# A change to a kernel

A Trainium2 kernel in Tile. Each change is traced through the code before it is run; then its result is given, and at the end why.

## The inputs

From the reference program:

~~~python
kernel_name = 'mk_adj_resnorm_d2_adj_512_70ba11'
def setup_inputs(seed: int = 0):
    np.random.seed(seed)
    _w = jnp.asarray
    def _rec_inputs():
        import jax
        import jax.numpy as jnp
        _gk = jax.random.key(seed)
        x = -0.0005207 + 1.001 * jax.random.normal(jax.random.fold_in(_gk, 1), (64, 256, 512), jnp.float32)
        _a = jax.random.bernoulli(jax.random.fold_in(_gk, 2), 0.0625, (64, 256, 256))
        _a = jnp.logical_or(_a, jnp.eye(256, dtype=bool))
        _af = _a.astype(jnp.float32)
        adj = _af
        _nm = jnp.ones((64, 256), dtype=bool)
        nodemask = _nm
        return x, adj, nodemask
    x, adj, nodemask = _rec_inputs()
    def _L0_gnn_setup():
        import jax, jax.numpy as jnp
        import numpy as np
        N = 4096
        F_IN = 512
        UNITS = 64
        HEADS = 8
        NEG_BIG = -10000000000.0
        key = jax.random.key(seed)
        ks = jax.random.split(key, 7)
        X = jax.random.normal(ks[0], (1, N, F_IN), dtype=jnp.float32)
        A = (jax.random.uniform(ks[1], (1, N, N)) < 0.008).astype(jnp.float32)
        A = jnp.maximum(A, jnp.eye(N, dtype=jnp.float32)[None])
        glorot = lambda k, shp: jax.random.uniform(k, shp, jnp.float32, -1.0, 1.0) * jnp.sqrt(6.0 / (shp[-2] + shp[-1]))
        W = glorot(ks[2], (HEADS, F_IN, UNITS))
        b = jnp.zeros((HEADS, UNITS), dtype=jnp.float32)
        a_self = glorot(ks[3], (HEADS, UNITS, 1))[..., 0]
        a_neigh = glorot(ks[4], (HEADS, UNITS, 1))[..., 0]
        return {'X': X, 'A': A, 'W': W, 'b': b, 'a_self': a_self, 'a_neigh': a_neigh}
    _L0_gnn_all = _L0_gnn_setup()
    _L0_gnn_in = {k: v for k, v in _L0_gnn_all.items() if k in ('W', 'b', 'a_self', 'a_neigh', )}
    del _L0_gnn_all
    def _L1_gnn_setup():
        import jax, jax.numpy as jnp
        import numpy as np
        HEADS = 8
        DIM_HEAD = 64
        LA = 0.33
        LD = 0.33
        LG = 0.33
        key = jax.random.key(seed)
        ks = jax.random.split(key, 6)
        B, N, D = (4, 1024, 512)
        inner = HEADS * DIM_HEAD
        x = jax.random.normal(ks[0], (B, N, D), jnp.float32)
        mask = jax.random.uniform(ks[1], (B, N)) < 0.9
        adjacency_mat = (jax.random.uniform(ks[2], (B, N, N)) < 0.05).astype(jnp.float32)
        distance_mat = jax.random.uniform(ks[3], (B, N, N), jnp.float32) * 5.0
        W_qkv = jax.random.normal(ks[4], (D, inner * 3), jnp.float32) * 0.02
        W_out = jax.random.normal(ks[5], (inner, D), jnp.float32) * 0.02
        b_out = jnp.zeros((D,), jnp.float32)
        return {'x': x, 'mask': mask, 'adjacency_mat': adjacency_mat, 'distance_mat': distance_mat, 'W_qkv': W_qkv, 'W_out': W_out, 'b_out': b_out}
    _L1_gnn_all = _L1_gnn_setup()
    _L1_gnn_in = {k: v for k, v in _L1_gnn_all.items() if k in ('W_qkv', 'W_out', 'b_out', )}
    del _L1_gnn_all
    return {
        "x": x,
        "adj": adj,
        "nodemask": nodemask,
        "L0_gnn_W": _L0_gnn_in["W"],
        "L0_gnn_b": _L0_gnn_in["b"],
        "L0_gnn_a_self": _L0_gnn_in["a_self"],
        "L0_gnn_a_neigh": _L0_gnn_in["a_neigh"],
        "L1_gnn_W_qkv": _L1_gnn_in["W_qkv"],
        "L1_gnn_W_out": _L1_gnn_in["W_out"],
        "L1_gnn_b_out": _L1_gnn_in["b_out"],
    }
~~~

## The kernel

This version passes the check below.

~~~python
from contextlib import ExitStack
import concourse.bass as bass
import concourse.tile as tile
from concourse import mybir
from concourse.masks import make_identity
from concourse._compat import with_exitstack
FT = mybir.dt.float32
U8 = mybir.dt.uint8
AF = mybir.ActivationFunctionType
ALU = mybir.AluOpType
AX = mybir.AxisListType
@with_exitstack
def kernel_body(
    ctx: ExitStack,
    tc: tile.TileContext,
    x: bass.AP,
    adj: bass.AP,
    nodemask: bass.AP,
    w0: bass.AP,
    b0: bass.AP,
    a_self: bass.AP,
    a_neigh: bass.AP,
    w_qkv: bass.AP,
    w_out: bass.AP,
    b_out: bass.AP,
    out: bass.AP,
):
    nc = tc.nc
    P = 128
    NB, N, F = x.shape
    H, _, U = w0.shape
    T = N // P
    C = F // P
    HG = H // 2
    UA = U + 1
    NEG = 1e10
    HIDE = 2.0**100
    TINY = 1e-30
    LA = 0.33
    L_BOTH = 0.33
    EPS = 1e-5
    consts = ctx.enter_context(tc.tile_pool(name="consts", bufs=1))
    io = ctx.enter_context(tc.tile_pool(name="io", bufs=3))
    work = ctx.enter_context(tc.tile_pool(name="work", bufs=2))
    small = ctx.enter_context(tc.tile_pool(name="small", bufs=4))
    dram = ctx.enter_context(
        tc.tile_pool(name="dram", bufs=3, space=bass.MemoryType.DRAM)
    )
    psum = ctx.enter_context(
        tc.tile_pool(name="psum", bufs=2, space=bass.MemoryType.PSUM)
    )
    def ps_tile(shape, name):
        return psum.tile(shape, FT, tag="mm", name=name, bufs=4)
    matmul = nc.tensor.matmul
    def transpose(dst, src):
        nc.tensor.transpose(dst, src, ident[: src.shape[0], : src.shape[0]])
    traced, last = set(), {}
    def in_order():
        new = []
        for ins in reversed(nc.cur_bb.bb.instructions):
            if ins.name in traced:
                break
            traced.add(ins.name)
            new.append(ins)
        for ins in reversed(new):
            if ins.engine == mybir.EngineType.SP:
                continue
            if ins.engine in last:
                tc.add_manual_dep(
                    ins,
                    last[ins.engine],
                    mybir.DependencyInfo(
                        mybir.DependencyClass.NoSync, mybir.DependencyReason.DATA
                    ),
                    reason="order of the source",
                )
            last[ins.engine] = ins.name
    X, ADJ, MROW = {}, {}, {}
    def load(b):
        X[b] = io.tile([P, T, F], FT, tag="x", name=f"x_{b}", bufs=3)
        nc.sync.dma_start(X[b], x[b].rearrange("(t p) f -> p t f", p=P))
        ADJ[b] = io.tile([P, T, N], FT, tag="adj", name=f"adj_{b}", bufs=3)
        nc.sync.dma_start(ADJ[b], adj[b].rearrange("(t p) n -> p t n", p=P))
        MROW[b] = io.tile([P, N], U8, tag="mask", name=f"mask_{b}", bufs=4)
        nc.sync.dma_start(MROW[b], nodemask[b].partition_broadcast(P))
    load(0)
    w0_sb = consts.tile([P, C, H, U], FT, name="w0_sb")
    for c in range(C):
        nc.sync.dma_start(
            w0_sb[:, c], w0[:, c * P : (c + 1) * P, :].rearrange("h p u -> p h u")
        )
    mask_sb = io.tile([NB, N], U8, tag="mask", name="mask_sb", bufs=4)
    nc.sync.dma_start(mask_sb, nodemask)
    b0_bc = consts.tile([P, F], FT, name="b0_bc")
    nc.scalar.dma_start(b0_bc, b0.rearrange("h u -> (h u)").partition_broadcast(P))
    bo_bc = consts.tile([P, F], FT, name="bo_bc")
    nc.scalar.dma_start(bo_bc, b_out.partition_broadcast(P))
    wqkv_sb = consts.tile([P, C, 3, H, U], FT, name="wqkv_sb")
    for c in range(C):
        for s in range(3):
            nc.scalar.dma_start(
                wqkv_sb[:, c, s],
                w_qkv[c * P : (c + 1) * P, :].rearrange(
                    "p (h s u) -> p s h u", s=3, u=U
                )[:, s],
            )
    wo_sb = consts.tile([P, C, F], FT, name="wo_sb")
    nc.scalar.dma_start(wo_sb, w_out.rearrange("(c p) f -> p c f", p=P))
    ident = consts.tile([P, P], FT, name="ident")
    make_identity(nc, ident)
    eps = consts.tile([P, 1], FT, name="eps")
    nc.vector.memset(eps, EPS)
    neg = consts.tile([P, 1], FT, name="neg")
    nc.vector.memset(neg, -NEG)
    ones = consts.tile([P, P // 4], FT, name="ones")
    nc.vector.memset(ones, 1.0 / LA)
    mhalf = consts.tile([P, T], FT, name="mhalf")
    nc.vector.memset(mhalf, -0.5)
    wa = consts.tile([P, C, 2, H], FT, name="wa")
    for s, a in enumerate((a_self, a_neigh)):
        a_bc = work.tile([P, H, U], FT, tag="oT", name=f"a_bc_{s}", bufs=1)
        nc.sync.dma_start(
            a_bc.rearrange("p h u -> p (h u)"),
            a.rearrange("h u -> (h u)").partition_broadcast(P),
        )
        for c in range(C):
            prod = work.tile([P, H, U], FT, tag="o", name=f"prod_{c}_{s}", bufs=1)
            nc.vector.tensor_mul(prod, w0_sb[:, c], a_bc)
            nc.vector.tensor_reduce(wa[:, c, s], prod, AX.X, ALU.add)
    for c in range(C):
        nc.vector.tensor_scalar_mul(wqkv_sb[:, c, 0], wqkv_sb[:, c, 0], U**-0.5)
    maskf = work.tile([NB, N], FT, tag="far", name="maskf", bufs=1)
    nc.vector.tensor_copy(maskf, mask_sb)
    pm = ps_tile([P, T, NB], "pm")
    for t in range(T):
        transpose(pm[:, t, :], maskf[:, t * P : (t + 1) * P])
    hide = consts.tile([P, T, NB], FT, name="hide")
    nc.vector.tensor_scalar(hide, pm, -1.0, HIDE, op0=ALU.add, op1=ALU.mult)
    m33 = consts.tile([P, T, NB], FT, name="m33")
    nc.vector.tensor_scalar_mul(m33, pm, L_BOTH)
    def transposed(src, dst, b, what):
        def one(t):
            pt = ps_tile([P, C, P], f"pt_{what}_{b}_{t}")
            for c in range(C):
                transpose(pt[:, c, :], src[:, t, c * P : (c + 1) * P])
            nc.scalar.copy(dst[:, :, t * P : (t + 1) * P], pt)
        return one
    def weighted(g, t, weights, v, b, what):
        av = ps_tile([P, HG, UA], f"av_{what}_{b}_{g}_{t}")
        for k in range(HG):
            h = g * HG + k
            for j in range(T):
                matmul(
                    av[:, k, :],
                    weights[h][:, j, t * P : (t + 1) * P],
                    v[:, j, h, :],
                    start=(j == 0),
                    stop=(j == T - 1),
                )
        return av
    def layernorm(dst, src, b, what):
        mv = small.tile([P, T, 2], FT, tag="mv", name=f"mv_{what}_{b}")
        for t in range(T):
            st = small.tile([P, 6], FT, tag="st", name=f"st_{what}_{b}_{t}")
            nc.vector.bn_stats(st, src[:, t, :])
            nc.vector.bn_aggr(mv[:, t, :], st)
        rstd = small.tile([P, T], FT, tag="rstd", name=f"rstd_{what}_{b}")
        nc.gpsimd.tensor_scalar_add(rstd, mv[:, :, 1], EPS)
        nc.gpsimd.tensor_tensor(rstd, rstd, mhalf, op=ALU.pow)
        shift = small.tile([P, T], FT, tag="shift", name=f"shift_{what}_{b}")
        nc.vector.scalar_tensor_tensor(
            shift, mv[:, :, 0], -1.0, rstd, op0=ALU.mult, op1=ALU.mult
        )
        for t in range(T):
            nc.scalar.activation(
                dst[:, t, :],
                src[:, t, :],
                AF.Identity,
                bias=shift[:, t : t + 1],
                scale=rstd[:, t : t + 1],
            )
    V0, GB, CCOL, AT, CT, MF = {}, {}, {}, {}, {}, {}
    def proj0(b):
        xT = work.tile([P, C, N], FT, tag="xT", name=f"xT_{b}")
        feat = work.tile([P, T, H, U], FT, tag="feat", name=f"feat_{b}", bufs=1)
        V0[b] = work.tile([P, T, H, UA], FT, tag="v0", name=f"v0_{b}")
        GB[b] = work.tile([P, H, N + 1], FT, tag="gb", name=f"gb_{b}", bufs=1)
        AT[b] = work.tile([P, T, N], FT, tag="at", name=f"at_{b}")
        CT[b] = work.tile([P, T, N], FT, tag="ct", name=f"ct_{b}", bufs=4)
        ecol = small.tile([P, T, 2, H], FT, tag="ecol", name=f"ecol_{b}", bufs=2)
        CCOL[b] = small.tile([P, T, H], FT, tag="ccol", name=f"ccol_{b}", bufs=2)
        wcol = small.tile([P, T, H], FT, tag="wcol", name=f"wcol_{b}", bufs=2)
        tr = transposed(X[b], xT, b, "x")
        def adjacency():
            pa = ps_tile([P, T, N], f"pa_{b}")
            for j in range(T):
                for t in range(T):
                    transpose(
                        pa[:, j, t * P : (t + 1) * P],
                        ADJ[b][:, t, j * P : (j + 1) * P],
                    )
            far = work.tile([P, T, N], FT, tag="far", name=f"far_{b}", bufs=1)
            nc.scalar.activation(far, pa, AF.Exp, scale=-1.0)
            nc.scalar.activation(AT[b], pa, AF.Exp, bias=neg, scale=NEG)
            nc.vector.tensor_add(CT[b], pa, far)
            mrow = MF[b] = small.tile([P, N], FT, tag="mf", name=f"mf_{b}", bufs=3)
            nc.gpsimd.tensor_copy(mrow, MROW[b])
            for j in range(T):
                nc.vector.scalar_tensor_tensor(
                    CT[b][:, j, :],
                    CT[b][:, j, :],
                    m33[:, j, b : b + 1],
                    mrow,
                    op0=ALU.mult,
                    op1=ALU.mult,
                )
            even = work.tile([P, N], FT, tag="far", name=f"even_{b}", bufs=1)
            nc.gpsimd.tensor_scalar(
                even, mrow, -LA / N, LA / N, op0=ALU.mult, op1=ALU.add
            )
            for j in range(T):
                nc.gpsimd.tensor_add(CT[b][:, j, :], CT[b][:, j, :], even)
        def logits():
            pe = ps_tile([P, T, 2 * H], f"pe_{b}")
            for t in range(T):
                for c in range(C):
                    matmul(
                        pe[:, t, :],
                        xT[:, c, t * P : (t + 1) * P],
                        wa[:, c].rearrange("p s h -> p (s h)"),
                        start=(c == 0),
                        stop=(c == C - 1),
                    )
            nc.vector.tensor_copy(ecol.rearrange("p t s h -> p t (s h)"), pe)
        def rows():
            pr = ps_tile([H, 2, N], f"pr_{b}")
            for s in range(2):
                for t in range(T):
                    transpose(pr[:, s, t * P : (t + 1) * P], ecol[:, t, s, :])
            grow = small.tile([H, N + 1], FT, tag="grow", name=f"grow_{b}", bufs=2)
            nb = small.tile([H, 1], FT, tag="nb", name=f"nb_{b}", bufs=2)
            nc.vector.tensor_reduce(grow[:, N : N + 1], pr[:, 1, :], AX.X, ALU.max)
            nc.vector.tensor_scalar_mul(nb, grow[:, N : N + 1], -0.8)
            nc.scalar.activation(
                grow[:, :N], pr[:, 0, :], AF.Exp, bias=nb, scale=-0.8
            )
            nc.vector.tensor_scalar(
                grow[:, :N], grow[:, :N], 1.0, TINY, op0=ALU.min, op1=ALU.max
            )
            gs = dram.tile([H, N + 1], FT, tag="gs", name=f"gs_{b}")
            nc.sync.dma_start(gs, grow)
            nc.sync.dma_start(
                GB[b].rearrange("p h n -> p (h n)"),
                gs.rearrange("h n -> (h n)").partition_broadcast(P),
            )
        def columns():
            nd = small.tile([P, T, H], FT, tag="nd", name=f"nd_{b}", bufs=2)
            nc.vector.tensor_sub(
                nd,
                ecol[:, :, 1, :],
                GB[b][:, :, N].unsqueeze(1).to_broadcast([P, T, H]),
            )
            nc.scalar.activation(CCOL[b], nd, AF.Exp, scale=0.8)
            nc.scalar.activation(wcol, nd, AF.Exp, scale=0.2)
        def features(t):
            pf = ps_tile([P, F], f"pf_{b}_{t}")
            for c in range(C):
                matmul(
                    pf,
                    xT[:, c, t * P : (t + 1) * P],
                    w0_sb[:, c].rearrange("p h u -> p (h u)"),
                    start=(c == 0),
                    stop=(c == C - 1),
                )
            nc.scalar.copy(feat[:, t].rearrange("p h u -> p (h u)"), pf)
        def scaled(t):
            nc.gpsimd.tensor_mul(
                V0[b][:, t, :, :U],
                feat[:, t],
                wcol[:, t, :].unsqueeze(2).to_broadcast([P, H, U]),
            )
            nc.gpsimd.tensor_copy(V0[b][:, t, :, U], wcol[:, t, :])
        return dict(
            xT=tr,
            logits=logits,
            rows=rows,
            columns=columns,
            adjacency=adjacency,
            features=features,
            scaled=scaled,
        )
    X1 = {}
    def attend0(b):
        o = work.tile([P, T, F], FT, tag="o", name=f"o0_{b}", bufs=1)
        X1[b] = io.tile([P, T, F], FT, tag="x1", name=f"x1_{b}", bufs=3)
        pT = {}
        def weights(h):
            pT[h] = work.tile([P, T, N], FT, tag="pT", name=f"pT_{b}_{h}", bufs=8)
            for j in range(T):
                nc.vector.scalar_tensor_tensor(
                    pT[h][:, j, :],
                    GB[b][:, h, :N],
                    CCOL[b][:, j, h : h + 1],
                    AT[b][:, j, :],
                    op0=ALU.max,
                    op1=ALU.mult,
                )
        def values(g, t):
            av = weighted(g, t, pT, V0[b], b, "h0")
            rec = small.tile([P, HG], FT, tag="rec", name=f"rec0_{b}_{g}_{t}")
            nc.vector.reciprocal(rec, av[:, :, U])
            s = slice(g * HG * U, (g + 1) * HG * U)
            nc.vector.tensor_mul(
                o[:, t, s].rearrange("p (h u) -> p h u", u=U),
                av[:, :, :U],
                rec.unsqueeze(2).to_broadcast([P, HG, U]),
            )
            nc.gpsimd.tensor_add(o[:, t, s], o[:, t, s], b0_bc[:, s])
        def end():
            for t in range(T):
                nc.vector.scalar_tensor_tensor(
                    o[:, t, :], o[:, t, :], 0.0, X[b][:, t, :], op0=ALU.max, op1=ALU.add
                )
            layernorm(X1[b], o, b, "l0")
            X.pop(b)
        return dict(weights=weights, values=values, end=end)
    QK, V1 = {}, {}
    def proj1(b):
        hT = work.tile([P, C, N], FT, tag="xT", name=f"hT_{b}")
        QK[b] = work.tile([P, HG, 2, N], FT, tag="qk", name=f"qk_{b}", bufs=1)
        V1[b] = work.tile([P, T, H, U], FT, tag="v1", name=f"v1_{b}")
        tr = transposed(X1[b], hT, b, "h")
        def qk(g):
            pq = ps_tile([P, 2, N], f"pq_{b}_{g}")
            for s in range(2):
                for c in range(C):
                    matmul(
                        pq[:, s, :],
                        wqkv_sb[:, c, s, 2 * g : 2 * g + 2, :].rearrange(
                            "p h u -> p (h u)"
                        ),
                        hT[:, c, :],
                        start=(c == 0),
                        stop=(c == C - 1),
                    )
            nc.scalar.copy(QK[b][:, g], pq)
        def values(t):
            pv = ps_tile([P, F], f"pv_{b}_{t}")
            for c in range(C):
                matmul(
                    pv,
                    hT[:, c, t * P : (t + 1) * P],
                    wqkv_sb[:, c, 2].rearrange("p h u -> p (h u)"),
                    start=(c == 0),
                    stop=(c == C - 1),
                )
            nc.scalar.copy(V1[b][:, t].rearrange("p h u -> p (h u)"), pv)
        return dict(hT=tr, qk=qk, values=values)
    PROBS, REC = {}, {}
    def softmax1(b):
        PROBS[b] = [
            work.tile([P, 2, T, N], FT, tag="p", name=f"p_{b}_{g}", bufs=6)
            for g in range(HG)
        ]
        REC[b] = work.tile([P, 4, 2, N], FT, tag="rb", name=f"rb_{b}", bufs=1)
        both = {}
        def scores(g):
            pz = psum.tile([P, 2, T, N], FT, tag="sc", name=f"pz_{b}_{g}", bufs=2)
            for j in range(T):
                for r in range(2):
                    rows = slice(r * U, (r + 1) * U)
                    matmul(
                        pz[:, r, j, :],
                        QK[b][rows, g, 1, j * P : (j + 1) * P],
                        QK[b][rows, g, 0, :],
                        start=True,
                        stop=True,
                    )
            p = PROBS[b][g]
            for j in range(T):
                nc.scalar.activation(
                    p[:, :, j, :], pz[:, :, j, :], AF.Exp, bias=hide[:, j, b : b + 1]
                )
            both[g] = work.tile([P, 2, N], FT, tag="both", name=f"both_{b}_{g}", bufs=3)
            nc.vector.scalar_tensor_tensor(
                both[g], p[:, :, 0, :], TINY, p[:, :, 1, :], op0=ALU.add, op1=ALU.add
            )
        def sums(pd, g):
            for r in range(2):
                k = 2 * (g % 2) + r
                matmul(
                    pd[k * 32 : (k + 1) * 32, g // 2, :],
                    ones,
                    both[g][:, r, :],
                    start=True,
                    stop=True,
                    tile_position=(0, 32 * k),
                )
        def reciprocals():
            pd = ps_tile([P, 2, N], f"pd_{b}")
            for g in range(HG):
                sums(pd, g)
            rec = work.tile([P, 2, N], FT, tag="rec1", name=f"rec1_{b}", bufs=1)
            nc.vector.reciprocal(rec, pd)
            nc.vector.tensor_mul(
                rec, rec, MF[b].unsqueeze(1).to_broadcast([P, 2, N])
            )
            rs = dram.tile([4, 2, N], FT, tag="rs", name=f"rs_{b}")
            nc.sync.dma_start(rs, rec[0:P:32])
            nc.sync.dma_start(
                REC[b].rearrange("p k g n -> p (k g n)"),
                rs.rearrange("k g n -> (k g n)").partition_broadcast(P),
            )
        return dict(scores=scores, reciprocals=reciprocals)
    def attend1(b):
        oT = work.tile([P, C, N], FT, tag="oT", name=f"oT_{b}", bufs=1)
        av = {}
        def weights(g):
            p = PROBS[b][g]
            for r in range(2):
                k = 2 * (g % 2) + r
                nc.gpsimd.tensor_mul(
                    p[:, r],
                    p[:, r],
                    REC[b][:, k, g // 2, :].unsqueeze(1).to_broadcast([P, T, N]),
                )
                nc.vector.tensor_add(p[:, r], p[:, r], CT[b])
        def values(g):
            if g % 2 == 0:
                av[0] = ps_tile([P, 2, N], f"av1_{b}_{g}")
            for j in range(T):
                for r in range(2):
                    matmul(
                        av[0][r * U : (r + 1) * U, g % 2, :],
                        V1[b][:, j, 2 * g + r, :],
                        PROBS[b][g][:, r, j, :],
                        start=(j == 0),
                        stop=(j == T - 1),
                    )
            if g % 2 == 1:
                nc.scalar.copy(oT[:, g - 1 : g + 1, :], av[0])
        def residual():
            for t in range(T):
                nc.gpsimd.tensor_add(X1[b][:, t, :], X1[b][:, t, :], bo_bc)
        def project(t):
            po = ps_tile([P, F], f"po_{b}_{t}")
            for c in range(C):
                matmul(
                    po,
                    oT[:, c, t * P : (t + 1) * P],
                    wo_sb[:, c, :],
                    start=(c == 0),
                    stop=(c == C - 1),
                )
            nc.vector.tensor_add(X1[b][:, t, :], po, X1[b][:, t, :])
        def end():
            layernorm(X1[b], X1[b], b, "l1")
            nc.sync.dma_start(out[b].rearrange("(t p) f -> p t f", p=P), X1[b])
        return dict(
            weights=weights, residual=residual, values=values, project=project, end=end
        )
    stages = dict(
        proj0=proj0, attend0=attend0, proj1=proj1, softmax1=softmax1, attend1=attend1
    )
    S = {}
    def do(stage, b, step, *args):
        if 0 <= b < NB:
            if (stage, b) not in S:
                S[stage, b] = stages[stage](b)
            S[stage, b][step](*args)
            in_order()
    def attention0_beside_projections1(b):
        do("proj1", b - 1, "qk", 0)
        do("attend0", b, "weights", 4)
        do("attend0", b, "weights", 5)
        do("attend1", b - 2, "weights", 0)
        do("proj1", b - 1, "qk", 1)
        do("attend0", b, "weights", 6)
        do("attend0", b, "weights", 7)
        do("attend0", b, "values", 0, 0)
        do("attend1", b - 2, "weights", 1)
        do("proj1", b - 1, "qk", 2)
        do("attend0", b, "values", 0, 1)
        do("attend1", b - 2, "weights", 2)
        do("proj1", b - 1, "qk", 3)
        do("attend0", b, "values", 1, 0)
        do("attend1", b - 2, "weights", 3)
        do("proj1", b - 1, "values", 0)
        do("attend0", b, "values", 1, 1)
        do("proj0", b + 1, "xT", 0)
        do("proj0", b + 1, "xT", 1)
        do("attend0", b, "end")
        do("attend1", b - 2, "residual")
        do("proj1", b - 1, "values", 1)
    def attention1_beside_projections0(b):
        for g in range(HG):
            do("attend1", b - 2, "values", g)
        do("softmax1", b - 1, "scores", 0)
        do("softmax1", b - 1, "scores", 1)
        do("proj0", b + 1, "logits")
        do("proj0", b + 1, "features", 0)
        do("softmax1", b - 1, "scores", 2)
        do("softmax1", b - 1, "scores", 3)
        do("proj0", b + 1, "rows")
        do("attend1", b - 2, "project", 0)
        do("proj0", b + 1, "adjacency")
        do("softmax1", b - 1, "reciprocals")
        do("proj0", b + 1, "features", 1)
        do("proj1", b, "hT", 0)
        do("proj1", b, "hT", 1)
        do("proj0", b + 1, "columns")
        for t in range(T):
            do("proj0", b + 1, "scaled", t)
        do("attend1", b - 2, "project", 1)
        do("attend1", b - 2, "end")
        for h in range(HG):
            do("attend0", b + 1, "weights", h)
    if NB > 1:
        load(1)
    for b in range(-1, NB + 2):
        if 0 <= b and b + 2 < NB:
            load(b + 2)
        attention0_beside_projections1(b)
        attention1_beside_projections0(b)
_INS = [
    "x",
    "adj",
    "nodemask",
    "L0_gnn_W",
    "L0_gnn_b",
    "L0_gnn_a_self",
    "L0_gnn_a_neigh",
    "L1_gnn_W_qkv",
    "L1_gnn_W_out",
    "L1_gnn_b_out",
]
def kernel(**inputs):
    import numpy as _np
    import concourse.bacc as _bacc
    import concourse.tile as _tile
    from concourse import mybir as _mybir
    from concourse.bass_utils import run_bass_kernel_spmd as _run
    nc = _bacc.Bacc("TRN2", target_bir_lowering=False, num_devices=1)
    arrays, args = {}, []
    for name in _INS:
        a = _np.ascontiguousarray(inputs[name])
        if a.dtype == _np.bool_:
            a = a.view(_np.uint8)
        arrays[f"in_{name}_dram"] = a
        args.append(
            nc.dram_tensor(
                f"in_{name}_dram",
                a.shape,
                _mybir.dt.from_np(a.dtype),
                kind="ExternalInput",
            ).ap()
        )
    args.append(
        nc.dram_tensor(
            "out_0_dram", inputs["x"].shape, _mybir.dt.float32, kind="ExternalOutput"
        ).ap()
    )
    with _tile.TileContext(nc) as tc:
        kernel_body(tc, *args)
    r = _run(nc, [arrays], core_ids=[0])
    return r.results[0]["out_0_dram"]
~~~

## The check

Each version is built for the chip and then run in the instruction-level simulator with its race detector on. The run must end, and the outputs must be finite and agree with the reference within bounds. A version can fail by a data race, a semaphore race, a deadlock, NaN or inf, wrong values, a read of memory that it has not written, or a refusal by the build. The simulator fills memory that was never written with NaN and refuses most reads of bytes that still belong to an earlier tile. Tile gives a tile its slot at its first write; tiles of one tag take their slots in the order in which the code first writes them, while other ready work may be reordered; a deadlock over slots is found when the kernel is built.

## Change 1, to the kernel above

~~~diff
--- before.py
+++ after.py
@@ -85,27 +85,46 @@
         nc.sync.dma_start(MROW[b], nodemask[b].partition_broadcast(P))
     load(0)
     w0_sb = consts.tile([P, C, H, U], FT, name="w0_sb")
+    a_bc = [
+        work.tile([P, H, U], FT, tag=tag, name=f"a_bc_{tag}", bufs=bufs)
+        for tag, bufs in (("oT", 1), ("p", 6))
+    ]
+    mask_sb = io.tile([NB, N], U8, tag="mask", name="mask_sb", bufs=4)
     for c in range(C):
         nc.sync.dma_start(
             w0_sb[:, c], w0[:, c * P : (c + 1) * P, :].rearrange("h p u -> p h u")
         )
-    mask_sb = io.tile([NB, N], U8, tag="mask", name="mask_sb", bufs=4)
-    nc.sync.dma_start(mask_sb, nodemask)
+        if c == 0:
+            nc.sync.dma_start(mask_sb, nodemask)
+            for a, dst in zip((a_self, a_neigh), a_bc):
+                nc.sync.dma_start(
+                    dst.rearrange("p h u -> p (h u)"),
+                    a.rearrange("h u -> (h u)").partition_broadcast(P),
+                )
     b0_bc = consts.tile([P, F], FT, name="b0_bc")
-    nc.scalar.dma_start(b0_bc, b0.rearrange("h u -> (h u)").partition_broadcast(P))
-    bo_bc = consts.tile([P, F], FT, name="bo_bc")
-    nc.scalar.dma_start(bo_bc, b_out.partition_broadcast(P))
+    nc.sync.dma_start(b0_bc, b0.rearrange("h u -> (h u)").partition_broadcast(P))
+    if NB > 1:
+        load(1)
     wqkv_sb = consts.tile([P, C, 3, H, U], FT, name="wqkv_sb")
-    for c in range(C):
-        for s in range(3):
-            nc.scalar.dma_start(
+    for s in range(3):
+        for c in range(C):
+            nc.sync.dma_start(
                 wqkv_sb[:, c, s],
                 w_qkv[c * P : (c + 1) * P, :].rearrange(
                     "p (h s u) -> p s h u", s=3, u=U
                 )[:, s],
             )
+    KG = P // (N // 16)
+    rowmask = consts.tile([P, NB, 16], U8, name="rowmask")
+    for k in range(KG):
+        nc.sync.dma_start(
+            rowmask[k * P // KG : (k + 1) * P // KG],
+            nodemask.rearrange("b (n c) -> n b c", c=16),
+        )
+    bo_bc = consts.tile([P, F], FT, name="bo_bc")
+    nc.sync.dma_start(bo_bc, b_out.partition_broadcast(P))
     wo_sb = consts.tile([P, C, F], FT, name="wo_sb")
-    nc.scalar.dma_start(wo_sb, w_out.rearrange("(c p) f -> p c f", p=P))
+    nc.sync.dma_start(wo_sb, w_out.rearrange("(c p) f -> p c f", p=P))
     ident = consts.tile([P, P], FT, name="ident")
     make_identity(nc, ident)
     eps = consts.tile([P, 1], FT, name="eps")
@@ -116,19 +135,6 @@
     nc.vector.memset(ones, 1.0 / LA)
     mhalf = consts.tile([P, T], FT, name="mhalf")
     nc.vector.memset(mhalf, -0.5)
-    wa = consts.tile([P, C, 2, H], FT, name="wa")
-    for s, a in enumerate((a_self, a_neigh)):
-        a_bc = work.tile([P, H, U], FT, tag="oT", name=f"a_bc_{s}", bufs=1)
-        nc.sync.dma_start(
-            a_bc.rearrange("p h u -> p (h u)"),
-            a.rearrange("h u -> (h u)").partition_broadcast(P),
-        )
-        for c in range(C):
-            prod = work.tile([P, H, U], FT, tag="o", name=f"prod_{c}_{s}", bufs=1)
-            nc.vector.tensor_mul(prod, w0_sb[:, c], a_bc)
-            nc.vector.tensor_reduce(wa[:, c, s], prod, AX.X, ALU.add)
-    for c in range(C):
-        nc.vector.tensor_scalar_mul(wqkv_sb[:, c, 0], wqkv_sb[:, c, 0], U**-0.5)
     maskf = work.tile([NB, N], FT, tag="far", name="maskf", bufs=1)
     nc.vector.tensor_copy(maskf, mask_sb)
     pm = ps_tile([P, T, NB], "pm")
@@ -138,6 +144,15 @@
     nc.vector.tensor_scalar(hide, pm, -1.0, HIDE, op0=ALU.add, op1=ALU.mult)
     m33 = consts.tile([P, T, NB], FT, name="m33")
     nc.vector.tensor_scalar_mul(m33, pm, L_BOTH)
+    wa = consts.tile([P, C, 2, H], FT, name="wa")
+    for c in range(C):
+        for s in range(2):
+            prod = work.tile([P, H, U], FT, tag="o", name=f"prod_{c}_{s}", bufs=1)
+            nc.vector.tensor_mul(prod, w0_sb[:, c], a_bc[s])
+            nc.vector.tensor_reduce(wa[:, c, s], prod, AX.X, ALU.add)
+    def scale_q():
+        for c in range(C):
+            nc.vector.tensor_scalar_mul(wqkv_sb[:, c, 0], wqkv_sb[:, c, 0], U**-0.5)
     def transposed(src, dst, b, what):
         def one(t):
             pt = ps_tile([P, C, P], f"pt_{what}_{b}_{t}")
@@ -272,7 +287,7 @@
                     start=(c == 0),
                     stop=(c == C - 1),
                 )
-            nc.scalar.copy(feat[:, t].rearrange("p h u -> p (h u)"), pf)
+            nc.vector.tensor_add(feat[:, t].rearrange("p h u -> p (h u)"), pf, b0_bc)
         def scaled(t):
             nc.gpsimd.tensor_mul(
                 V0[b][:, t, :, :U],
@@ -315,7 +330,6 @@
                 av[:, :, :U],
                 rec.unsqueeze(2).to_broadcast([P, HG, U]),
             )
-            nc.gpsimd.tensor_add(o[:, t, s], o[:, t, s], b0_bc[:, s])
         def end():
             for t in range(T):
                 nc.vector.scalar_tensor_tensor(
@@ -396,35 +410,45 @@
                     stop=True,
                     tile_position=(0, 32 * k),
                 )
-        def reciprocals():
+        REC1 = {}
+        def row_sums():
             pd = ps_tile([P, 2, N], f"pd_{b}")
             for g in range(HG):
                 sums(pd, g)
-            rec = work.tile([P, 2, N], FT, tag="rec1", name=f"rec1_{b}", bufs=1)
-            nc.vector.reciprocal(rec, pd)
-            nc.vector.tensor_mul(
-                rec, rec, MF[b].unsqueeze(1).to_broadcast([P, 2, N])
-            )
+            den = work.tile([P, 2, N], FT, tag="den", name=f"den_{b}", bufs=1)
+            nc.scalar.copy(den, pd)
+            ds = dram.tile([4, 2, N], FT, tag="ds", name=f"ds_{b}")
+            nc.sync.dma_start(ds, den[0:P:32])
+            rec = REC1[0] = small.tile(
+                [P, 16], FT, tag="rec1", name=f"rec1_{b}", bufs=2
+            )
+            nc.sync.dma_start(rec, ds.rearrange("k g (m c) -> (k g m) c", c=16))
+        def invert():
+            rec = REC1[0]
+            nc.vector.reciprocal(rec, rec)
+            nc.vector.tensor_mul(rec, rec, rowmask[:, b])
             rs = dram.tile([4, 2, N], FT, tag="rs", name=f"rs_{b}")
-            nc.sync.dma_start(rs, rec[0:P:32])
+            nc.sync.dma_start(rs.rearrange("k g (m c) -> (k g m) c", c=16), rec)
             nc.sync.dma_start(
                 REC[b].rearrange("p k g n -> p (k g n)"),
                 rs.rearrange("k g n -> (k g n)").partition_broadcast(P),
             )
-        return dict(scores=scores, reciprocals=reciprocals)
+        return dict(scores=scores, sums=row_sums, invert=invert)
     def attend1(b):
         oT = work.tile([P, C, N], FT, tag="oT", name=f"oT_{b}", bufs=1)
         av = {}
         def weights(g):
-            p = PROBS[b][g]
-            for r in range(2):
-                k = 2 * (g % 2) + r
-                nc.gpsimd.tensor_mul(
-                    p[:, r],
-                    p[:, r],
-                    REC[b][:, k, g // 2, :].unsqueeze(1).to_broadcast([P, T, N]),
-                )
-                nc.vector.tensor_add(p[:, r], p[:, r], CT[b])
+            p, k = PROBS[b][g], 2 * (g % 2)
+            nc.vector.tensor_mul(
+                p,
+                p,
+                REC[b][:, k : k + 2, g // 2, :]
+                .unsqueeze(2)
+                .to_broadcast([P, 2, T, N]),
+            )
+            nc.vector.tensor_add(
+                p, p, CT[b].unsqueeze(1).to_broadcast([P, 2, T, N])
+            )
         def values(g):
             if g % 2 == 0:
                 av[0] = ps_tile([P, 2, N], f"av1_{b}_{g}")
@@ -469,27 +493,41 @@
                 S[stage, b] = stages[stage](b)
             S[stage, b][step](*args)
             in_order()
+    def start():
+        do("proj0", 0, "xT", 0)
+        do("proj0", 0, "xT", 1)
+        do("proj0", 0, "features", 0)
+        do("proj0", 0, "features", 1)
+        do("proj0", 0, "logits")
+        do("proj0", 0, "rows")
+        do("proj0", 0, "adjacency")
+        do("proj0", 0, "columns")
+        for t in range(T):
+            do("proj0", 0, "scaled", t)
+        for h in range(HG):
+            do("attend0", 0, "weights", h)
     def attention0_beside_projections1(b):
         do("proj1", b - 1, "qk", 0)
         do("attend0", b, "weights", 4)
         do("attend0", b, "weights", 5)
-        do("attend1", b - 2, "weights", 0)
         do("proj1", b - 1, "qk", 1)
         do("attend0", b, "weights", 6)
         do("attend0", b, "weights", 7)
         do("attend0", b, "values", 0, 0)
-        do("attend1", b - 2, "weights", 1)
+        do("softmax1", b - 2, "invert")
+        do("attend1", b - 2, "weights", 0)
         do("proj1", b - 1, "qk", 2)
         do("attend0", b, "values", 0, 1)
-        do("attend1", b - 2, "weights", 2)
+        do("attend1", b - 2, "weights", 1)
         do("proj1", b - 1, "qk", 3)
         do("attend0", b, "values", 1, 0)
-        do("attend1", b - 2, "weights", 3)
+        do("attend1", b - 2, "weights", 2)
         do("proj1", b - 1, "values", 0)
         do("attend0", b, "values", 1, 1)
         do("proj0", b + 1, "xT", 0)
         do("proj0", b + 1, "xT", 1)
         do("attend0", b, "end")
+        do("attend1", b - 2, "weights", 3)
         do("attend1", b - 2, "residual")
         do("proj1", b - 1, "values", 1)
     def attention1_beside_projections0(b):
@@ -504,8 +542,8 @@
         do("proj0", b + 1, "rows")
         do("attend1", b - 2, "project", 0)
         do("proj0", b + 1, "adjacency")
-        do("softmax1", b - 1, "reciprocals")
         do("proj0", b + 1, "features", 1)
+        do("softmax1", b - 1, "sums")
         do("proj1", b, "hT", 0)
         do("proj1", b, "hT", 1)
         do("proj0", b + 1, "columns")
@@ -515,13 +553,48 @@
         do("attend1", b - 2, "end")
         for h in range(HG):
             do("attend0", b + 1, "weights", h)
-    if NB > 1:
-        load(1)
-    for b in range(-1, NB + 2):
-        if 0 <= b and b + 2 < NB:
+    def end():
+        b = NB - 1
+        do("proj1", b, "qk", 0)
+        do("proj1", b, "qk", 1)
+        do("softmax1", b - 1, "invert")
+        do("softmax1", b, "scores", 0)
+        do("softmax1", b, "scores", 1)
+        do("attend1", b - 1, "weights", 0)
+        do("attend1", b - 1, "weights", 1)
+        do("proj1", b, "qk", 2)
+        do("proj1", b, "qk", 3)
+        do("softmax1", b, "scores", 2)
+        do("softmax1", b, "scores", 3)
+        do("proj1", b, "values", 0)
+        do("softmax1", b, "sums")
+        do("attend1", b - 1, "weights", 2)
+        do("attend1", b - 1, "weights", 3)
+        do("proj1", b, "values", 1)
+        do("attend1", b - 1, "residual")
+        do("attend1", b, "residual")
+        for g in range(HG):
+            do("attend1", b - 1, "values", g)
+        do("softmax1", b, "invert")
+        do("attend1", b, "weights", 0)
+        do("attend1", b - 1, "project", 0)
+        do("attend1", b - 1, "project", 1)
+        for g in range(HG):
+            if g > 0:
+                do("attend1", b, "weights", g)
+            do("attend1", b, "values", g)
+        do("attend1", b - 1, "end")
+        do("attend1", b, "project", 0)
+        do("attend1", b, "project", 1)
+        do("attend1", b, "end")
+    start()
+    scale_q()
+    for b in range(NB):
+        if b + 2 < NB:
             load(b + 2)
         attention0_beside_projections1(b)
         attention1_beside_projections0(b)
+    end()
 _INS = [
     "x",
     "adj",
~~~

### Trace

1. Hunks in order.
- Startup loads: `a_bc` takes tags "oT" (bufs 1) and "p" (bufs 6). All loads move to `nc.sync`, `load(1)` comes early, and `rowmask` [128,64,16] U8 is new.
- `wa` is built later, and the Q scaling becomes `scale_q()`.
- `features(t)`: the DVE adds `b0_bc` while emptying `pf`; the later GpSimd add goes.
- `reciprocals` splits into `sums` (tags "den" in work, "ds" in dram, "rec1" in small with bufs 2) and `invert` (tag "rs", `REC[b]`).
- `attend1.weights`: two DVE operations over [P,2,T,N].
- Schedule: `start()`, later `invert` and weights, `features 1` moved ahead of `sums`, new `end()` with `scores` of the last batch interleaved, loop over 0..NB-1.

2. Constants: P=128, N=256, T=2, C=4, H=8, U=64, HG=4, NB=64.

3. `rowmask`: KG = 128 // 16 = 8. Each k writes 16 partitions from `nodemask.rearrange("b (n c) -> n b c", c=16)`, shape [16,64,16]. All 128 partitions are filled, and partition q holds block q mod 16. `rec` comes from `ds` as (k g m) c, so q = 32k+16g+m and q mod 16 = m. The mask matches the block, and `rowmask[:, b]` is [128,16] against `rec` [128,16].

4. Does `den[0:P:32]` read written rows? `sums` writes partitions 32k..32k+31 for k=0..3 in both g//2 columns, so all of `pd` is written, and the ACT copy fills `den`. The DRAM trips run through dram-pool tiles, whose dependences Tile tracks.

5. Is the bias still correct? `feat` = xW+b0 is scaled by `wcol`, and column U of V0 is `wcol`. Division by that same sum returns b0 exactly once, up to rounding. `b0_bc` is loaded before `features`. One PSUM input and one SBUF input are legal on the DVE.

6. `attend1.weights`: REC[:, k:k+2, g//2, :] is [P,2,256], unsqueezed to [P,2,1,256] and broadcast over T. Row r uses k+r, as before. CT broadcasts over r. REC has one slot: `invert(b)` fills it in trip b+2, the four weights calls read it in that trip, and the next `invert` comes a trip later.

7. `start()`: weights 0..3 of batch 0 are written before the loop's 4..7, and `xT`, `features`, `logits`, `rows`, `columns` and `scaled` are in dependency order. `scale_q` precedes the first `qk`. `a_bc` slots are released once `wa` is done, before any p or oT tile.

8. The moved `features 1`: how many "mm" tiles does the trip hold? The order from scores is now
`scores 2`, `scores 3`, `rows` (pr), `project 0` (po), `adjacency` (pa), `features 1` (pf), `sums` (pd).
Tag "mm" has bufs=4. Before the change the order was pr, po, pa, pd, then pf.

9. What holds the DVE here? `both[g]` has tag "both", bufs=3, yet `scores` makes four of them before `sums` reads any. `both_3` therefore needs the slot of `both_0`, released only by the PE matmul of `sums(pd, 0)`. The DVE stands at `both_3` until PE reaches that matmul. `in_order()` chains every non-SP engine in source order, so the DVE cannot run the later reduce on `pr` first, nor can PE pull `sums` ahead.

10. Old order, trip b=2: with the DVE held, PE fills pr_3, po_0_0, pa_3, pd_1. That is exactly four slots. pe_3 and pf_3_0 have been read before `both_3`, so they are free. `sums(pd,0)` runs, `both_0` frees and the DVE resumes. The passing version closes with no slot to spare.

11. New order, trip b=0: softmax1(-1) is skipped, so nothing is held. Trip b=1: softmax1(0) runs, project(-1) is skipped, and the tiles are pr_2, pa_2, pf_2_1, pd_0: four, which fit.

12. New order, trip b=2: `attend1(0).project 0` now exists. PE fills pr_3, po_0_0, pa_3, pf_3_1. The first write of pd_1 is the fifth and needs pr_3's slot or another of the four.
- pr_3 is read by `tensor_reduce` on the DVE, after `both_1_3` in source order.
- po_0_0 is read by a DVE `tensor_add`, later still.
- pa_3 is read by ACT exps, which sit behind the `grow` exp needing `nb` from the DVE, and by a DVE add.
- pf_3_1 is read by the new DVE `tensor_add`.

None can free before `both_1_3` runs, and `both_1_3` needs the matmul into pd_1. The cycle is pd_1 slot → pr_3 reduce → `both_1_3` → sums(0) matmul → pd_1 slot.

13. Could another slot break the cycle? The `pz` tiles use tag "sc" with two buffers, separate from "mm". The `pe` and `pf_0` slots are already among the four reused. The cycle does not depend on timing.

14. `end()`: tag "p" has bufs=6. Batch 62 holds four tiles, and `scores(63,0)` and `(63,1)` take the other two. `scores(63,2)` needs p_62_0's slot, whose last reader is `attend1(62).values(0)` on PE. In source order PE must first run `sums(63)`, which needs `both_63_2`, computed from p_63_2. This is a second cycle, independent of the first.

15. Space: `den` (2 KiB) replaces the old `rec1` (2 KiB), with 1 KiB for `rowmask` and about 128 bytes for the new `rec1`. Growth is small. The PSUM total is unchanged at 4+4 banks.

16. Weighing: masks, bias, shapes and REC lifetime close. Two slot cycles remain, both certain because `in_order()` fixes the engine orders. The earlier is in trip b=2 over "mm" and "both"; the later is in `end()` over "p". The forecast is a deadlock found when slots are assigned at build.

Verdict before the run: it deadlocks (chance of passing: 4 in 100).

### Result

The version deadlocked.

~~~text
DeadlockException: Deadlock detected!
Tile x_6_1492 (needed by I-1493, InstDMACopy from kernel.py::81) is waiting for a slot of tag 'x' of pool 'io' (bufs=3); all of that tag's slots are held by x_3_463, x_4_764, x_5_1128.
Tile mask_8_2224 (needed by I-2225, InstDMACopy from kernel.py::85) is waiting for a slot of tag 'mask' of pool 'io' (bufs=4); all of that tag's slots are held by mask_4_768, mask_5_1132, mask_6_1496, mask_7_1860.
Tile both_1_3_1010 (needed by I-1011, InstTensorScalarPtr from kernel.py::399) is waiting for a slot of tag 'both' of pool 'work' (bufs=3); all of that tag's slots are held by both_1_0_967, both_1_1_976, both_1_2_1001.
Tile adj_7_1858 (needed by I-1859, InstDMACopy from kernel.py::83) is waiting for a slot of tag 'adj' of pool 'io' (bufs=3); all of that tag's slots are held by adj_4_766, adj_5_1130, adj_6_1494.
Tile pd_1_1055 (needed by I-1056, InstMatmult from kernel.py::405) is waiting for a slot of tag 'mm' of pool 'psum' (bufs=4); all of that tag's slots are held by pa_3_1032, pf_3_1_1049, po_0_0_1026, pr_3_1012.
If the tiles on a line above must be live at the same time, raise bufs= for their tag or give some of them another tag.
  line 636, in kernel: with _tile.TileContext(nc) as tc:
~~~

## Trying a fix

Steps 9 and 12 found it: pd_1 waits for "mm", held by pr_3, po_0_0, pa_3, pf_3_1, while both_1_3 waits for "both", held by both_1_0 to both_1_2. Step 14's unreported "p" cycle in end() is mended also. The x, adj and mask waits likely follow.

~~~diff
--- before.py
+++ after.py
@@ -543,6 +543,6 @@
         do("attend1", b - 2, "project", 0)
         do("proj0", b + 1, "adjacency")
+        do("softmax1", b - 1, "sums")
         do("proj0", b + 1, "features", 1)
-        do("softmax1", b - 1, "sums")
         do("proj1", b, "hT", 0)
         do("proj1", b, "hT", 1)
@@ -563,4 +563,6 @@
         do("attend1", b - 1, "weights", 0)
         do("attend1", b - 1, "weights", 1)
+        do("attend1", b - 1, "values", 0)
+        do("attend1", b - 1, "values", 1)
         do("proj1", b, "qk", 2)
         do("proj1", b, "qk", 3)
@@ -574,5 +576,5 @@
         do("attend1", b - 1, "residual")
         do("attend1", b, "residual")
-        for g in range(HG):
+        for g in range(2, HG):
             do("attend1", b - 1, "values", g)
         do("softmax1", b, "invert")
~~~

Before `both_1_3`, PE needs only pr_3, po_0_0, pa_3 and pd_1: four slots. In `end()`, values 0 and 1 release two "p" slots before scores 2 and 3 claim them. No buffer is added; a fourth "both" buffer costs 2048 bytes where about 1280 of 208 KiB appear free. The remaining risks are that tight total and a fault in the untested mask or DRAM path; neither outweighs the closed cycles. Chance of passing: 88 in 100.

The patched version passed the check.

The run confirms that the patched version builds and passes the check; it was not run on a chip. The patch cures the cycle over "mm" and "both". It gives up the early `features` 1 of the change, and in `end()` the place of two `values` calls behind `sums`. That second hunk was not tested alone, so no run proves its need. A fourth "both" slot is another place to mend, if SBUF has room.

## Why change 1 failed

A slot returns only after its tile's last reader, and `in_order()` pins every engine except SP to source order. This rule comes from the code and the message. The passing kernel also has three "both" slots for four head pairs, but there `sums` came before `features` 1 and took the fourth "mm" slot. Its loop also ran all `values` of one batch before any `scores` of the next, which kept "p" within its slots.

On a chip. The build stops while the instructions are being ordered, so no program exists and nothing reaches a chip.

The trace in hindsight. Steps 8 to 12 decided it: they name trip b=2, which the message does not. Step 6 is false at the tail: "the next `invert` comes a trip later". `end()` runs `invert` for batches 62 and 63 both; the single slot stays safe because all four `weights` calls of batch 62 stand between them. The second cycle, of step 14, follows from the code, but the message does not reach it and no run showed it. The patched version lacks it: `values` 0 and 1 of batch 62 come before `scores` 2 and 3 of batch 63.

To carry over. When engine order is pinned to the source and a step that takes a rotating slot is moved ahead of an instruction that another waiting slot depends on, of the same tag or of another, count the live tiles of the tags concerned at that point. Do so in the first trip where every stage is active, and also in any start or tail that has an order of its own.
